# A change to a kernel

A Trainium2 kernel in Tile for eight cores. Each change is traced through the code before it is run; then its result is given, and at the end why.

## The inputs

From the reference program:

~~~python
kernel_name = 'mk_audio_tower_d1_tok_audfeat768_r4_4eade9'
~~~

The reference program's inputs, by name, type and shape, before any split over the cores:

~~~text
x: bfloat16 [128, 125, 192]
L0_tok_gamma: bfloat16 [192]
L0_tok_beta: bfloat16 [192]
L0_tok_w: bfloat16 [192]
L0_tok_b: bfloat16 [1]
L0_attn_w_qkv: bfloat16 [192, 2304]
L0_attn_w_out: bfloat16 [768, 192]
L0_attn_b_out: bfloat16 [192]
L0_ffn_shared_gate: bfloat16 [192, 384]
L0_ffn_shared_up: bfloat16 [192, 384]
L0_ffn_shared_down: bfloat16 [384, 192]
L0_ffn_routed_gate: bfloat16 [3, 192, 384]
L0_ffn_routed_up: bfloat16 [3, 192, 384]
L0_ffn_routed_down: bfloat16 [3, 384, 192]
L0_ffn_router_w: bfloat16 [192, 3]
L0_ffn_routing_bias: bfloat16 [3]
~~~

## The kernel

This version passes the check below.

~~~python
import numpy as np
import ml_dtypes
from contextlib import ExitStack
import concourse.bass as bass
import concourse.tile as tile
from concourse import mybir
BF = mybir.dt.bfloat16
F32 = mybir.dt.float32
I32 = mybir.dt.int32
ACT = mybir.ActivationFunctionType
ALU = mybir.AluOpType
AX = mybir.AxisListType
ET = mybir.EngineType
NB, NT, KP, D = 16, 125, 87, 192
H, DH, E, I = 12, 64, 3, 384
HP = H // 2
INNER = H * DH
BS = [4, 4, 4, 4]
NG = len(BS)
OB = [sum(BS[:g]) for g in range(NG)]
MB = max(BS)
PM = 116
def gt(g):
    return BS[g] * KP
def nch(g):
    return -(-gt(g) // PM)
def cn(g):
    return -(-gt(g) // nch(g))
def c0(g, c):
    return min(c * cn(g), gt(g) - cn(g))
EPS = 1e-5
BIG = 1e26
TAB = "exp_and_others"
TAB0 = "natural_log_exp_and_others"
def input_shard_spec():
    return {"x": (("core_a", "core_b", "hbm"), None, None)}
def kernel(tc, ins, outs):
    nc = tc.nc
    out = outs[0]
    x = ins["x"]
    ident_np = np.eye(128, dtype=np.float32).astype(ml_dtypes.bfloat16)
    iota_np = np.broadcast_to(np.arange(KP, dtype=np.float32), (128, KP)).astype(ml_dtypes.bfloat16)
    cb_np = np.concatenate([ident_np, iota_np], axis=1)
    tri_np = np.where(np.arange(NT)[None, :] < np.arange(128)[:, None], -1e-30, 0.0).astype(np.float32)
    cb_d = nc.inline_tensor(np.ascontiguousarray(cb_np), name="cbf")
    tri_d = nc.inline_tensor(tri_np, name="ctri")
    with ExitStack() as es:
        cp = es.enter_context(tc.sbuf_pool(name="const", bufs=1))
        wk = es.enter_context(tc.sbuf_pool(name="work", bufs=2))
        pp = es.enter_context(tc.psum_pool(name="ps", bufs=8))
        es.enter_context(tc.manual_schedule(engines={ET.PE, ET.Activation, ET.DVE, ET.Pool}))
        TT = nc.vector.tensor_tensor
        STT = nc.vector.scalar_tensor_tensor
        TS = nc.vector.tensor_scalar
        MM = nc.tensor.matmul
        def ps(dtype=F32):
            return pp.tile([128, 512 if dtype == F32 else 1024], dtype, name="bank", tag="bank")
        dma = nc.sync.dma_start
        cb = cp.tile([128, 128 + KP], BF, name="cb")
        tri = cp.tile([128, NT], F32, name="tri")
        x_sb = cp.tile([128, NB, D], BF, name="x_sb")
        gb = cp.tile([128, 3, D], BF, name="gb")
        b0 = cp.tile([128, 1], BF, name="b0")
        xv = x[:, :, :].rearrange("b n d -> n b d")
        def load_x(g):
            dma(out=x_sb[:NT, OB[g]:OB[g] + BS[g], :], in_=xv[:, OB[g]:OB[g] + BS[g], :])
        load_x(0)
        dma(out=gb[:, 0, :], in_=ins["L0_tok_gamma"][:].partition_broadcast(128))
        dma(out=gb[:, 1, :], in_=ins["L0_tok_w"][:].partition_broadcast(128))
        dma(out=cb[:, :], in_=cb_d[:, :])
        dma(out=tri[:, :], in_=tri_d[:, :])
        dma(out=gb[:, 2, :], in_=ins["L0_tok_beta"][:].partition_broadcast(128))
        dma(out=b0[:, :], in_=ins["L0_tok_b"][:].partition_broadcast(128))
        load_x(1)
        wqkv = cp.tile([128, 2, 3 * INNER], BF, name="wqkv")
        dma(out=wqkv[:, 0, :], in_=ins["L0_attn_w_qkv"][0:128, :])
        dma(out=wqkv[64:128, 1, :], in_=ins["L0_attn_w_qkv"][128:192, :])
        load_x(2)
        load_x(3)
        ident = cb[:, 0:128]
        iota = cb[:, 128:128 + KP]
        dma(out=x_sb[NT:NT + 1, :, :], in_=ins["L0_attn_b_out"][:].partition_broadcast(NB).unsqueeze(0))
        wo = cp.tile([128, HP, D], BF, name="wo")
        dma(out=wo[:, :, :], in_=ins["L0_attn_w_out"][:, :].rearrange("(a p) d -> p a d", p=128))
        rw = cp.tile([128, 3, E], BF, name="rw")
        rwd = ins["L0_ffn_router_w"]
        dma(out=rw[:, 0, :], in_=rwd[0:128, :])
        dma(out=rw[0:64, 1, :], in_=rwd[128:192, :])
        dma(out=rw[64:128, 1, :], in_=rwd[0:64, :])
        dma(out=rw[:, 2, :], in_=rwd[64:192, :])
        rb = cp.tile([128, E], BF, name="rb")
        dma(out=rb[:, :], in_=ins["L0_ffn_routing_bias"][:].partition_broadcast(128))
        wgu = cp.tile([128, 2, 2, 4, I], BF, name="wgu")
        for j, nm in enumerate(("gate", "up")):
            s = ins["L0_ffn_shared_" + nm]
            r = ins["L0_ffn_routed_" + nm]
            dma(out=wgu[:, 0, j, 0, :], in_=s[0:128, :])
            dma(out=wgu[0:64, 1, j, 0, :], in_=s[128:192, :])
            dma(out=wgu[:, 0, j, 1:4, :], in_=r[:, 0:128, :].rearrange("e k i -> k e i"))
            dma(out=wgu[0:64, 1, j, 1:4, :], in_=r[:, 128:192, :].rearrange("e k i -> k e i"))
        wd = cp.tile([128, 4, 3, D], BF, name="wd")
        dma(out=wd[:, 0, :, :], in_=ins["L0_ffn_shared_down"][:, :].rearrange("(a p) d -> p a d", p=128))
        dma(out=wd[:, 1:4, :, :].rearrange("p e a d -> p (e a) d"),
            in_=ins["L0_ffn_routed_down"][:, :, :].rearrange("e (a p) d -> p (e a) d", p=128))
        ones = cp.tile([128, 1], BF, name="ones")
        P = cp.tile([128, NB, 2 * PM + KP], BF, name="P")
        V1 = [cp.tile([128, MB, H, DH + 1], BF, name=f"V{i}") for i in range(2)]
        zz = cp.tile([128, NB, H], F32, name="zz")
        am = cp.tile([128, 4], F32, name="am")
        fl = cp.tile([128, 1], F32, name="fl")
        epst = cp.tile([128, 1], F32, name="epst")
        nc.gpsimd.memset(epst[:, :], EPS)
        mhalf = cp.tile([128, MB], F32, name="mhalf")
        nmr = cp.tile([128, NB], F32, name="nmr")
        nc.gpsimd.memset(mhalf[:, :], -0.5)
        nc.gpsimd.memset(P[96:128, 0:BS[0], PM:PM + KP], 1.0)
        nc.vector.memset(wqkv[0:64, 1, :], 0.0)
        nc.vector.memset(V1[0][:, :, :, DH:], 1.0)
        nc.vector.memset(P[:, :, 0:PM], 0.0)
        nc.gpsimd.memset(P[96:128, OB[1]:OB[2], PM:PM + KP], 1.0)
        nc.gpsimd.memset(V1[1][:, :, :, DH:], 1.0)
        nc.gpsimd.memset(ones[:, :], 1.0)
        nc.gpsimd.memset(fl[:, :], 0.0)
        nc.gpsimd.memset(P[:, 0:OB[1], PM + KP:], 0.0)
        nc.gpsimd.memset(P[96:128, OB[2]:, PM:PM + KP], 1.0)
        def fills():
            nc.gpsimd.memset(P[:, OB[1]:, PM + KP:], 0.0)
            nc.gpsimd.memset(wgu[64:128, 1, :, :, :].bitcast(F32), 0.0)
        nc.scalar.preload_act_table_set(TAB0)
        gw = cp.tile([128, D], F32, name="gw")
        junk = cp.tile([128, 2, D], F32, name="junk")
        gsum = cp.tile([128, 1], F32, name="gsum")
        bsum = cp.tile([128, 1], F32, name="bsum")
        csum = cp.tile([128, 1], F32, name="csum")
        xn = cp.tile([128, NB, D], BF, name="xn")
        rank = cp.tile([128, NB], F32, name="rank")
        sc = cp.tile([128, NB], F32, name="sc")
        rstd = cp.tile([128, NB], F32, name="rstd")
        mv = cp.tile([128, NB, 2], F32, name="mv")
        G = [dict() for _ in range(NG)]
        MC = max(nch(g) for g in range(NG))
        def rsqrt(o, var, tmp):
            nc.gpsimd.tensor_scalar(out=tmp, in0=var, scalar1=EPS, scalar2=None, op0=ALU.add)
            nc.gpsimd.tensor_tensor(out=o, in0=tmp, in1=mhalf[:o.shape[0], 0:o.shape[1]], op=ALU.pow)
        ticks = [0]
        due = {}
        def defer(d, f):
            due.setdefault(ticks[0] + d, []).append(f)
        def run(fs):
            for f in fs:
                ticks[0] += 1
                for q in due.pop(ticks[0], []):
                    q()
                f()
        def chain(fs, first=1, per=1):
            for i, f in enumerate(fs):
                defer(first + i // per, f)
        def flush():
            while due:
                ticks[0] += 1
                for q in due.pop(ticks[0], []):
                    q()
        def sel_a(g, per=1):
            bs = range(OB[g], OB[g] + BS[g])
            gs = slice(OB[g], OB[g] + BS[g])
            nb = BS[g]
            n = NT
            dot = wk.tile([128, MB], F32, name="dot")
            st = wk.tile([128, MB, 6], F32, name="st")
            t = wk.tile([128, 6, MB], F32, name="tsm")
            ib = wk.tile([128, MB], I32, name="ib")
            s3 = wk.tile([128, 3, MB], BF, name="s3")
            G[g]["s3"] = s3
            mean, var = mv[:n, gs, 0], mv[:n, gs, 1]
            y, y2, a, u, r, v = (t[:n, i, 0:nb] for i in range(6))
            def bn(i):
                nc.vector.bn_stats(out=st[:n, i, :], in_=x_sb[:n, bs[i], :])
            def ag(i):
                nc.vector.bn_aggr(out=mv[:n, bs[i], :], in_=st[:n, i, :])
            def dt(i):
                STT(out=junk[:n, i % 2], in0=x_sb[:n, bs[i], :], scalar=1.0, in1=gw[:n], op0=ALU.mult, op1=ALU.mult,
                    accum_out=dot[:n, i:i + 1])
            def acts():
                nc.scalar.activation(out=v, in_=var, func=ACT.Ln, bias=epst[:n, 0:1])
                nc.scalar.activation(out=y, in_=v, func=ACT.Exp, scale=-0.5)
            def sq():
                TT(out=y2, in0=y, in1=y, op=ALU.mult)
            def vy():
                STT(out=a, in0=var, scalar=EPS, in1=y2, op0=ALU.add, op1=ALU.mult)
            def wf():
                TS(out=a, in0=a, scalar1=-0.5, scalar2=1.5, op0=ALU.mult, op1=ALU.add)
            def yw():
                TT(out=y, in0=y, in1=a, op=ALU.mult)
            def shift():
                TS(out=ib[:n, 0:nb], in0=v.bitcast(I32), scalar1=1, scalar2=None, op0=ALU.arith_shift_right)
            def magic():
                TS(out=y.bitcast(I32), in0=ib[:n, 0:nb], scalar1=-1, scalar2=0x5f375a86, op0=ALU.mult, op1=ALU.add)
            def ve():
                TS(out=v, in0=var, scalar1=EPS, scalar2=None, op0=ALU.add)
            def cen():
                STT(out=u, in0=mean, scalar=gsum[:n, 0:1], in1=dot[:n, 0:nb], op0=ALU.mult, op1=ALU.add)
            def uy():
                TT(out=u, in0=u, in1=y, op=ALU.mult)
            def fin():
                TT(out=r, in0=u, in1=a, op=ALU.mult)
            def rs():
                TT(out=rstd[:n, gs], in0=y, in1=a, op=ALU.mult)
            def nm():
                STT(out=nmr[:n, gs], in0=mean, scalar=-1.0, in1=rstd[:n, gs], op0=ALU.mult, op1=ALU.mult)
            def sc1():
                TS(out=s3[:n, 0, 0:nb], in0=r, scalar1=csum[:n, 0:1], scalar2=None, op0=ALU.add)
                TS(out=sc[:n, gs], in0=r, scalar1=csum[:n, 0:1], scalar2=None, op0=ALU.add)
            def sc2():
                TT(out=s3[:n, 1, 0:nb], in0=sc[:n, gs], in1=s3[:n, 0, 0:nb], op=ALU.subtract)
                TT(out=v, in0=sc[:n, gs], in1=s3[:n, 0, 0:nb], op=ALU.subtract)
            def sc3():
                TT(out=s3[:n, 2, 0:nb], in0=v, in1=s3[:n, 1, 0:nb], op=ALU.subtract)
            def norm():
                for b in bs:
                    if g == 0:
                        nc.scalar.activation(out=xn[:n, b, :], in_=x_sb[:n, b, :], func=ACT.Identity,
                                             scale=rstd[:n, b:b + 1], bias=nmr[:n, b:b + 1])
                    else:
                        nc.gpsimd.tensor_scalar(out=xn[:n, b, :], in0=x_sb[:n, b, :], scalar1=rstd[:n, b:b + 1],
                                                scalar2=nmr[:n, b:b + 1], op0=ALU.mult, op1=ALU.add)
            def weights():
                STT(out=gw[:], in0=gb[:, 0, :], scalar=1.0, in1=gb[:, 1, :], op0=ALU.mult, op1=ALU.mult, accum_out=gsum[:])
            def bias():
                STT(out=junk[:, 0], in0=gb[:, 2, :], scalar=1.0, in1=gb[:, 1, :], op0=ALU.mult, op1=ALU.mult,
                    accum_out=bsum[:])
                TS(out=gsum[:], in0=gsum[:], scalar1=-1.0, scalar2=None, op0=ALU.mult)
            def both(*f):
                return lambda: [q() for q in f]
            B = lambda i: (lambda: bn(i))
            A = lambda i: (lambda: ag(i))
            T = lambda i: (lambda: dt(i))
            stats = [B(0)] + [both(B(i), A(i - 1)) for i in range(1, nb)]
            if g == 0:
                fs = stats + [weights, A(nb - 1), acts, bias, T(0), lambda: TT(out=csum[:], in0=bsum[:], in1=b0[:], op=ALU.add),
                              T(1), sq, T(2), vy, *([T(3)] if nb > 3 else []), wf, cen, rs, uy, nm, fin, norm, sc1, sc2, sc3]
                for f in fs:
                    f()
                return
            fs = stats + [both(A(nb - 1), T(0)), T(1)]
            if g == 1:
                fs += [both(acts, lambda: nc.scalar.preload_act_table_set(TAB))] + [T(i) for i in range(2, nb)]
            else:
                fs += [both(ve, T(2))] + [T(i) for i in range(3, nb)] + [shift, magic, sq, vy, wf, yw, cen, sq, vy, wf, yw]
            fs += [both(sq, cen), vy, both(wf, uy), both(rs, fin), nm, both(sc1, norm), sc2, sc3]
            chain(fs, per=per)
        def sel_b(g):
            bs = range(OB[g], OB[g] + BS[g])
            n = NT
            s3 = G[g]["s3"]
            sr = [ps() for _ in range(-(-BS[g] // 4))]
            row = lambda i: sr[i // 4][:n, (i % 4) * n:(i % 4 + 1) * n]
            for i, b in enumerate(bs):
                for k in range(3):
                    MM(row(i), lhsT=s3[:n, k, i:i + 1].to_broadcast([n, n]), rhs=ident[:n, :n], start=(k == 0), stop=(k == 2))
            jk = wk.tile([128, 2, NT], BF, name="jk")
            def rk(b, i):
                STT(out=jk[:n, i % 2], in0=row(i), scalar=sc[:n, b:b + 1], in1=tri[:n],
                    op0=ALU.subtract, op1=ALU.is_gt, accum_out=rank[:n, b:b + 1])
            def oh(b):
                TS(out=P[:n, b, PM:PM + KP], in0=iota[:n], scalar1=rank[:n, b:b + 1], scalar2=None, op0=ALU.is_equal)
            for i, b in enumerate(bs):
                rk(b, i)
                if i > 0:
                    oh(b - 1)
            oh(bs[-1])
        def sel_c(g):
            n = NT
            T = gt(g)
            G[g]["xnT"] = xnT = wk.tile([128, 2, MB * KP], BF, name="xnT")
            for k in range(2):
                gx = ps()
                for i in range(BS[g]):
                    b = OB[g] + i
                    MM(gx[:, i * KP:(i + 1) * KP], lhsT=xn[:n, b, k * 64:k * 64 + 128], rhs=P[:n, b, PM:PM + KP],
                       start=True, stop=True)
                if k == 0 or g > 0:
                    nc.scalar.copy(out=xnT[:, k, 0:T], in_=gx[:, 0:T])
                else:
                    nc.vector.tensor_copy(out=xnT[:, k, 0:T], in_=gx[:, 0:T])
        def alloc_qkv(g):
            G[g]["qT"] = wk.tile([128, HP, MB * KP], BF, name="qT")
            G[g]["kT"] = wk.tile([128, HP, MB * KP], BF, name="kT")
            G[g]["oT"] = wk.tile([128, HP, MB * KP], BF, name="oT")
        def qk_unit(g, p):
            xnT = G[g]["xnT"]
            T = gt(g)
            for j in range(2):
                t = ps()
                e0 = j * INNER + p * 128
                for k in range(2):
                    MM(t[:, 0:T], lhsT=wqkv[:, k, e0:e0 + 128], rhs=xnT[:, k, 0:T], start=(k == 0), stop=(k == 1))
                if j == 0:
                    nc.scalar.copy(out=G[g]["qT"][:, p, 0:T], in_=t[:, 0:T])
                else:
                    (nc.scalar.copy if p % 2 else nc.vector.tensor_copy)(out=G[g]["kT"][:, p, 0:T], in_=t[:, 0:T])
        def v_unit(g, b):
            xnT = G[g]["xnT"]
            bs = slice(b * KP, (b + 1) * KP)
            for j in range(2):
                t = ps()
                e0 = 2 * INNER + j * 384
                for k in range(2):
                    MM(t[:KP, 0:384], lhsT=xnT[:, k, bs], rhs=wqkv[:, k, e0:e0 + 384], start=(k == 0), stop=(k == 1))
                nc.scalar.copy(out=V1[g % 2][:KP, b, j * 6:(j + 1) * 6, 0:DH],
                               in_=t[:KP, 0:384].rearrange("p (h d) -> p h d", h=6))
        def qkv_units(g):
            alloc_qkv(g)
            return [lambda p=p: qk_unit(g, p) for p in range(HP)] + [lambda b=b: v_unit(g, b) for b in range(BS[g])]
        def at_r(g, u, mx=False):
            qT, kT = G[g]["qT"], G[g]["kT"]
            b, hf = divmod(u, 2)
            bs = slice(b * KP, (b + 1) * KP)
            w = 3 * KP
            def scores(T, a, bb, start):
                for j in range(3):
                    for par in range(2):
                        r = slice(par * 64, par * 64 + 64)
                        MM(T[par][:KP, j * KP:(j + 1) * KP], lhsT=a[r, hf * 3 + j, bs], rhs=bb[r, hf * 3 + j, bs],
                           start=start, stop=True, skip_group_check=not start)
            if mx:
                S = [ps(), ps()]
                scores(S, qT, kT, True)
                nm = wk.tile([128, 2, 3], BF, name="nm", bufs=1)
                for par in range(2):
                    nc.vector.tensor_reduce(out=nm[:KP, par], in_=S[par][:KP, 0:w].rearrange("p (j m) -> p j m", j=3),
                                            axis=AX.X, op=ALU.max, negate=True)
            T = [ps(), ps()]
            if mx:
                for par in range(2):
                    for j in range(3):
                        MM(T[par][:KP, j * KP:(j + 1) * KP], lhsT=nm[:KP, par, j:j + 1].to_broadcast([KP, KP]),
                           rhs=ident[:KP, :KP], start=(j == 0), stop=False, skip_group_check=True)
            scores(T, kT, qT, not mx)
            at = wk.tile([128, 2, w], BF, name="at", bufs=4)
            for par in range(2):
                nc.scalar.activation(out=at[:KP, par, :], in_=T[par][:KP, 0:w], func=ACT.Exp, scale=DH ** -0.5)
            G[g]["at", u] = at
        def at_c(g, u):
            at = G[g]["at", u]
            b, hf = divmod(u, 2)
            O = ps()
            for j in range(3):
                for par in range(2):
                    i = 2 * j + par
                    MM(O[:KP, i * (DH + 1):(i + 1) * (DH + 1)], lhsT=at[:KP, par, j * KP:(j + 1) * KP],
                       rhs=V1[g % 2][:KP, b, hf * 6 + i, :], start=True, stop=True)
            if hf == 0:
                G[g]["o", b] = wk.tile([128, H, DH], BF, name="o", bufs=3)
            Ov = O[:KP, 0:6 * (DH + 1)].rearrange("p (h d) -> p h d", h=6)
            hs = slice(hf * 6, hf * 6 + 6)
            z = zz[:KP, OB[g] + b, hs]
            nc.vector.reciprocal(out=z, in_=Ov[:, :, DH])
            ob = G[g]["o", b]
            defer(1, lambda: TT(out=ob[:KP, hs, :], in0=Ov[:, :, 0:DH], in1=z.unsqueeze(2).to_broadcast([KP, 6, DH]), op=ALU.mult))
        def at_x(g, b):
            o = G[g]["o", b]
            tp = ps(BF)
            for p in range(HP):
                nc.tensor.transpose(tp[:, p * 88:p * 88 + KP], in_=o[:KP, 2 * p:2 * p + 2, :].rearrange("p h d -> p (h d)"),
                                    identity=ident[:KP, :KP])
            nc.scalar.copy(out=G[g]["oT"][:, :, b * KP:(b + 1) * KP], in_=tp[:, 0:HP * 88].rearrange("p (a n) -> p a n", a=HP)[:, :, 0:KP])
        def alloc_ffn(g):
            G[g]["h"] = wk.tile([128, MC, D], F32, name="h")
            G[g]["hn"] = wk.tile([128, MC, 2 * D], BF, name="hn")
            G[g]["hnT"] = wk.tile([128, 3, MB * KP], BF, name="hnT")
            G[g]["lp"] = None
        def wout(g, c):
            n = cn(g)
            hp = ps()
            hs = hp[:n, 0:D]
            t0 = c0(g, c)
            bl = list(range(t0 // KP, (t0 + n - 1) // KP + 1))
            for i, b in enumerate(bl):
                o = PM + t0 - b * KP
                MM(hs, lhsT=P[:NT + 1, OB[g] + b, o:o + n], rhs=x_sb[:NT + 1, OB[g] + b, :], start=(i == 0), stop=False)
            for p in range(HP):
                MM(hs, lhsT=G[g]["oT"][:, p, t0:t0 + n], rhs=wo[:, p, :], start=False, stop=(p == HP - 1))
            st = wk.tile([128, 6], F32, name="st2")
            nc.vector.bn_stats(out=st[:n, :], in_=hs)
            nc.scalar.copy(out=G[g]["h"][:n, c, :], in_=hs)
            m2 = wk.tile([128, 4], F32, name="m2", bufs=3)
            def stat():
                nc.vector.bn_aggr(out=m2[:n, 0:2], in_=st[:n, :])
                rsqrt(m2[:n, 2:3], m2[:n, 1:2], m2[:n, 3:4])
            G[g]["m2", c] = m2
            chain([stat, lambda: None, lambda: None, lambda: ln_a(g, c), lambda: ln_b(g, c)])
        def ln_a(g, c):
            n = cn(g)
            h, m2 = G[g]["h"], G[g]["m2", c]
            hf = wk.tile([128, D], F32, name="hf", bufs=3)
            for o in (hf[:n, :], G[g]["hn"][:n, c, 0:D]):
                TS(out=o, in0=h[:n, c, :], scalar1=m2[:n, 0:1], scalar2=m2[:n, 2:3], op0=ALU.subtract, op1=ALU.mult)
            G[g]["hf", c] = hf
        def ln_b(g, c):
            n = cn(g)
            hn, hf = G[g]["hn"], G[g]["hf", c]
            nc.gpsimd.tensor_tensor(out=hn[:n, c, D:], in0=hf[:n], in1=hn[:n, c, 0:D], op=ALU.subtract)
        def tr(g, c):
            n = cn(g)
            hn, hnT = G[g]["hn"], G[g]["hnT"]
            tp = ps(BF)
            for k in range(3):
                nc.tensor.transpose(tp[:, k * PM:k * PM + n], in_=hn[:n, c, k * 128:(k + 1) * 128], identity=ident[:n, :n])
            nc.scalar.copy(out=hnT[:, :, c0(g, c):c0(g, c) + n], in_=tp[:, 0:3 * PM].rearrange("p (k n) -> p k n", k=3)[:, :, 0:n])
        def router(g):
            n = cn(g)
            NCH = nch(g)
            hnT = G[g]["hnT"]
            lp = ps()
            for c in range(NCH):
                for k in range(3):
                    MM(lp[:n, c * E:(c + 1) * E], lhsT=hnT[:, k, c0(g, c):c0(g, c) + n], rhs=rw[:, k, :],
                       start=(k == 0), stop=(k == 2))
            r = wk.tile([128, 4, MC, E], F32, name="r")[:, :, 0:NCH, :]
            m = wk.tile([128, 2, MC, 1], F32, name="m")[:, :, 0:NCH, :]
            TT(out=r[:n, 0], in0=lp[:n, 0:NCH * E].rearrange("p (c e) -> p c e", c=NCH),
               in1=rb[:n].unsqueeze(1).to_broadcast([n, NCH, E]), op=ALU.add)
            nc.scalar.activation(out=r[:n, 1], in_=r[:n, 0], func=ACT.Exp, scale=-1.0)
            G[g]["cw"] = cw = wk.tile([128, MC, E], F32, name="cw")[:, 0:NCH, :]
            kp = r[:n, 2]
            chain([
                lambda: TS(out=r[:n, 1], in0=r[:n, 1], scalar1=1.0, scalar2=None, op0=ALU.add),
                lambda: nc.vector.reciprocal(out=r[:n, 0], in_=r[:n, 1]),
                lambda: nc.vector.tensor_reduce(out=m[:n, 0], in_=r[:n, 0], axis=AX.X, op=ALU.min),
                lambda: TT(out=r[:n, 1], in0=r[:n, 0], in1=m[:n, 0].to_broadcast([n, NCH, E]), op=ALU.not_equal),
                lambda: TT(out=m[:n, 1], in0=r[:n, 1, :, 1:2], in1=r[:n, 1, :, 2:3], op=ALU.mult),
                lambda: (TS(out=kp[:, :, 0:1], in0=m[:n, 1], scalar1=-1.0, scalar2=1.0, op0=ALU.mult, op1=ALU.add),
                         STT(out=kp[:, :, 1:2], in0=m[:n, 1], scalar=1.0, in1=r[:n, 1, :, 2:3], op0=ALU.add, op1=ALU.subtract),
                         nc.vector.tensor_copy(out=kp[:, :, 2:3], in_=r[:n, 1, :, 2:3])),
                lambda: TT(out=r[:n, 1], in0=kp, in1=r[:n, 0], op=ALU.mult),
                lambda: nc.vector.tensor_reduce(out=m[:n, 0], in_=r[:n, 1], axis=AX.X, op=ALU.add),
                lambda: nc.vector.reciprocal(out=m[:n, 1], in_=m[:n, 0]),
                lambda: TS(out=r[:n, 3], in0=r[:n, 1], scalar1=0.5, scalar2=None, op0=ALU.mult),
                lambda: TT(out=cw[:n], in0=r[:n, 3], in1=m[:n, 1].to_broadcast([n, NCH, E]), op=ALU.mult)])
        def gu_units(g):
            G[g]["hT"] = hT = wk.tile([128, 4, 3, MB * KP], BF, name="hT")
            T = gt(g)
            hnT = G[g]["hnT"]
            def unit(e, it):
                q = []
                for j in range(2):
                    q.append(ps())
                    for k in range(2):
                        MM(q[j][:, 0:T], lhsT=wgu[:, k, j, e, it * 128:(it + 1) * 128], rhs=hnT[:, k, 0:T],
                           start=(k == 0), stop=(k == 1))
                th = wk.tile([128, MB * KP], F32, name="th", bufs=3)
                sg = wk.tile([128, MB * KP], BF, name="sg", bufs=3)
                nc.scalar.activation(out=th[:, 0:T], in_=q[0][:, 0:T], func=ACT.Tanh, scale=0.5)
                pool = (0, 2, 1)[it] if e == 3 else (0, 2, 2)[it]
                if pool:
                    us = wk.tile([128, MB * KP], BF, name="us", bufs=3)
                    nc.scalar.copy(out=us[:, 0:T], in_=q[1][:, 0:T])
                def fin():
                    if pool == 2:
                        nc.gpsimd.tensor_tensor(out=hT[:, e, it, 0:T], in0=us[:, 0:T], in1=sg[:, 0:T], op=ALU.mult)
                    elif pool:
                        TT(out=hT[:, e, it, 0:T], in0=us[:, 0:T], in1=sg[:, 0:T], op=ALU.mult)
                    else:
                        TT(out=hT[:, e, it, 0:T], in0=q[1][:, 0:T], in1=sg[:, 0:T], op=ALU.mult)
                defer(1, lambda: STT(out=sg[:, 0:T], in0=th[:, 0:T], scalar=1.0, in1=q[0][:, 0:T], op0=ALU.add, op1=ALU.mult))
                defer(2, fin)
            return [lambda e=e, it=it: unit(e, it) for e in range(4) for it in range(3)]
        def dn_units(g, last=False):
            hT, h, cw = G[g]["hT"], G[g]["h"], G[g]["cw"]
            n = cn(g)
            y = wk.tile([128, MC, D + 2], BF, name="y")
            def unit(c):
                dn = [ps(), ps()]
                for e in range(4):
                    for it in range(3):
                        MM(dn[e // 2][:n, (e % 2) * D:(e % 2 + 1) * D], lhsT=hT[:, e, it, c0(g, c):c0(g, c) + n],
                           rhs=wd[:, e, it, :], start=(it == 0), stop=(it == 2))
                a = wk.tile([128, D], F32, name="a", bufs=4)
                def acc(e):
                    STT(out=(y[:n, c, 0:D] if e == 3 else a[:n]), in0=dn[e // 2][:n, (e % 2) * D:(e % 2 + 1) * D],
                        scalar=(cw[:n, c, e - 1:e] if e else 0.5), in1=(a[:n] if e else h[:n, c, :]),
                        op0=ALU.mult, op1=ALU.add)
                acc(0)
                if last:
                    for e in range(1, 4):
                        acc(e)
                else:
                    for e in range(1, 4):
                        defer(e, lambda e=e: acc(e))
            us = [lambda c=c: unit(c) for c in range(nch(g))]
            if last:
                return send3(g, y, us)
            return us + [lambda: defer(4, lambda: send(g, y))]
        def flag(y):
            zf = zz[:KP].rearrange("p b h -> p (b h)")
            nc.vector.tensor_reduce(out=am[:KP, 0:1], in_=zf, axis=AX.X, op=ALU.max)
            nc.vector.tensor_reduce(out=am[:KP, 1:2], in_=zf, axis=AX.X, op=ALU.min)
            TS(out=am[:KP, 2:3], in0=am[:KP, 0:1], scalar1=BIG, scalar2=None, op0=ALU.is_lt)
            TS(out=am[:KP, 3:4], in0=am[:KP, 1:2], scalar1=1.0 / BIG, scalar2=None, op0=ALU.is_gt)
            TT(out=am[:KP, 2:3], in0=am[:KP, 2:3], in1=am[:KP, 3:4], op=ALU.mult)
            TS(out=fl[:KP], in0=am[:KP, 2:3], scalar1=-1.0, scalar2=1.0, op0=ALU.mult, op1=ALU.add)
            nc.vector.tensor_copy(out=y[:PM, 0, D:], in_=fl[:PM].to_broadcast([PM, 2]))
        ov = out[:, :, :].rearrange("b k d -> (b k) d").rearrange("(r t) d -> t r d", r=8)
        def store(g, c, ev):
            s = c * cn(g) - c0(g, c)
            t0 = OB[g] * KP + c0(g, c)
            dma(out=ov[t0 + s:t0 + cn(g)], in_=ev[s:cn(g), :, 0:D])
        def send(g, y):
            ev = [wk.tile([128, 8, D + 2], BF, name=f"ev{c}") for c in range(nch(g))]
            es2 = ExitStack()
            cc = es2.enter_context(tc.collective(replica_groups=[list(range(8))],
                                                 shared_outs=[e[:cn(g), :, 0:D] for e in ev], sems=1))
            (recv,) = cc.sems
            inc = 0
            for c in range(nch(g)):
                inc += cc.remote_dma_broadcast_einops(ev[c][:cn(g), :, 0:D], y[:cn(g), c, 0:D], remote_sem=recv,
                                                      repeat="R p f -> S p R f")
            def rest():
                cc.wait_inc(recv, inc, acquire=[e[:cn(g), :, 0:D] for e in ev])
                es2.close()
                for c in range(nch(g)):
                    store(g, c, ev[c])
            defer(8, rest)
        def send3(g, y, us):
            ev = G[g]["ev"] = [wk.tile([128, 8, D + 2], BF, name=f"ev{c}") for c in range(nch(g))]
            es2 = ExitStack()
            w = [D + 2] + [D] * nch(g)
            cc = []
            def first():
                flag(y)
                cc.append(es2.enter_context(tc.collective(replica_groups=[list(range(8))],
                                                          shared_outs=[ev[c][:cn(g), :, 0:w[c]] for c in range(nch(g))], sems=nch(g))))
            def one(c):
                us[c]()
                cc[0].remote_dma_broadcast_einops(ev[c][:cn(g), :, 0:w[c]], y[:cn(g), c, 0:w[c]], remote_sem=cc[0].sems[c],
                                                  repeat="R p f -> S p R f")
            def last():
                for c in range(nch(g)):
                    cc[0].wait_inc(cc[0].sems[c], 16, acquire=[ev[c][:cn(g), :, 0:w[c]]])
                    store(g, c, ev[c])
                es2.close()
            return [first] + [lambda c=c: one(c) for c in range(nch(g))] + [last]
        def tail_steps(g, mx=False):
            alloc_ffn(g)
            R = lambda u: at_r(g, u, mx)
            C = lambda u: at_c(g, u)
            X = lambda b: at_x(g, b)
            W = lambda c: wout(g, c)
            Tr = lambda c: tr(g, c)
            nu = 2 * BS[g]
            nk = nch(g)
            need = lambda c: (c0(g, c) + cn(g) - 1) // KP
            seq = [[(R, 0), (R, 1)]]
            done = -1
            wd_ = 0
            for u in range(nu):
                st = [(C, u)]
                if u + 2 < nu:
                    st.append((R, u + 2))
                if u >= 3 and u % 2 == 1:
                    st.insert(0, (X, u // 2 - 1))
                    done = u // 2 - 1
                elif wd_ < nk and need(wd_) <= done:
                    st.insert(0, (W, wd_))
                    wd_ += 1
                seq.append(st)
            seq.append([])
            seq.append([(X, BS[g] - 1)])
            td = 0
            for c in range(wd_):
                if td < wd_ - 1:
                    pass
            while wd_ < nk:
                seq.append([(Tr, td)] if td < wd_ - 1 else [])
                td += bool(seq[-1])
                seq.append([(W, wd_)])
                wd_ += 1
            while td < nk:
                left = nk - td
                seq += ([[], [], []] if left == 1 else [[]]) + [[(Tr, td)]]
                td += 1
            seq.append([(lambda _: router(g), 0)])
            def step(st):
                for f, a in st:
                    f(a)
            return [lambda st=st: step(st) for st in seq]
        def merge(a, b):
            na, nb = len(a), len(b)
            j = 0
            r = []
            for i, f in enumerate(a):
                r.append(f)
                while j < nb and (j + 1) * na <= (i + 1) * nb:
                    r.append(b[j])
                    j += 1
            return r + b[j:]
        sel_a(0)
        sel_b(0)
        sel_c(0)
        q0 = qkv_units(0)
        run([lambda: sel_a(1, 2)] + q0[:7] + [lambda: None, lambda: sel_b(1)] + q0[7:] + [lambda: sel_c(1), fills])
        for g in range(NG):
            pre = [lambda: sel_a(g + 2, 2 if g == 0 else 1)] if g + 2 < NG else []
            mid = [lambda: sel_b(g + 2)] if g + 2 < NG else []
            post = [lambda: sel_c(g + 2)] if g + 2 < NG else []
            gu = gu_units(g - 1) if g > 0 else []
            dn = dn_units(g - 1) if g > 0 else []
            qk = qkv_units(g + 1) if g + 1 < NG else [lambda: None] * 4
            fill = pre + gu + qk[:3] + dn + qk[3:8] + mid + qk[8:] + post
            run(merge(tail_steps(g), fill))
        run(gu_units(NG - 1) + [lambda: None] * 2)
        run(dn_units(NG - 1, True))
        flush()
        bp = ps()
        MM(bp[:1, 0:8], lhsT=ones[:cn(NG - 1), 0:1], rhs=G[NG - 1]["ev"][0][:cn(NG - 1), :, D:D + 1].rearrange("p r o -> p (r o)"),
           start=True, stop=True)
        bad = cp.tile([1, 1], mybir.dt.int32, name="bad")
        nbf = cp.tile([1, 1], F32, name="nbf")
        nc.vector.tensor_reduce(out=nbf[:], in_=bp[:1, 0:8], axis=AX.X, op=ALU.add)
        nc.vector.tensor_copy(out=bad[:], in_=nbf[:])
        nbad = nc.values_load(bad[:1, :1], min_val=0, max_val=8 * 128)
        with tc.If(nbad > 0):
            for g in range(NG):
                sel_c(g)
                for stage in (qkv_units, lambda g: merge(tail_steps(g, True), [lambda: None] * 40), gu_units, dn_units):
                    run(stage(g))
                    flush()
~~~

## The check

Each version is built for the chip and then run in the instruction-level simulator with its race detector on. The run must end, and the outputs must be finite and agree with the reference within bounds. A version can fail by a data race, a semaphore race, a deadlock, NaN or inf, wrong values, a read of memory that it has not written, or a refusal by the build. The simulator fills memory that was never written with NaN and refuses most reads of bytes that still belong to an earlier tile. Tile gives a tile its slot at its first write; tiles of one tag take their slots in the order in which the code first writes them, while other ready work may be reordered; a deadlock over slots is found when the kernel is built. The race detector takes semaphore waits and drains, with what follows from them, as order. Queue order serves between TensorE's matmuls and transposes, except in the row-tile case below; on another engine it does not order a compute instruction's write after an earlier compute instruction's read, whatever the distance. It also counts as data races, when nothing orders them, two engines on one PSUM bank and 32-partition quadrant, reads included; two matmuls from different row tiles of one tiling mode into one bank and quadrant; and two Pool instructions in which different Q7 cores both read or both write the same 16 partitions, the cores being counted from each operand's start partition. A wait on an engine's compute instruction covers its earlier compute instructions. Most reads of SBUF or PSUM bytes last written under another tensor's name are refused, padding included.

## Change 1, to the kernel above

~~~diff
--- before.py
+++ after.py
@@ -15,7 +15,7 @@
 H, DH, E, I = 12, 64, 3, 384
 HP = H // 2
 INNER = H * DH
-BS = [4, 4, 4, 4]
+BS = [3, 4, 5, 4]
 NG = len(BS)
 OB = [sum(BS[:g]) for g in range(NG)]
 MB = max(BS)
~~~

### Trace

1. There is one hunk: `BS = [4, 4, 4, 4]` becomes `[3, 4, 5, 4]`. It moves OB to 0, 3, 7, 12 and MB to 5. gt becomes 261, 348, 435, 348; nch 3, 3, 4, 3; cn 87, 116, 109, 116; MC 4. It touches every MB/MC-sized tile, a new tag `ev3`, a second bank in `sel_b(2)`, and the lengths of the merged lists.

2. Bank widths. Group 2 writes `t[:, 0:T]` with T = 435 fp32, or 1740 bytes, inside one 2 KiB bank. In `sel_b`, `sr` gets ceil(5/4) = 2 tiles, and row 4 is `sr[1][:125, 0:125]`, so no row passes column 500.

3. Chunks of group 2: c0 = 0, 109, 218, min(327, 326) = 326. Column 326 is therefore computed twice. Does the output repeat or lose a row? `s = c * cn(g) - c0(g, c)` is 1 for c = 3, so the store writes `ev[1:109]` to rows 327..434. Chunk 2 ends at 326, so the rows are complete. In `hnT`, column 326 is rewritten with the same token's value, by the same engine, under tracked dependencies.

4. `wout` window `o = PM + t0 - b * KP`. For c = 3, b = 3 gives 181..290 and b = 4 gives 94..203, within the width of 319. The memsets use 0:3, 3:7 and 7: for the ones row, and 0:3 and 3: for the right padding, so all 16 batches are covered. Group 0 has one batch per chunk and o = 116.

5. Transposes with n = 109 or 87: the Trainium skill's PSUM page says 2-byte transposes write two slots at a time and an odd count zeroes the next half-word. Starts are k*116, which is even, and the spilled slot k*116+109 lies in the gap that `[:, :, 0:n]` skips.

6. Does `sel_b` still follow its chain? `sel_a(1, 2)`: 17 entries, last at +9; `sel_b(1)` is 9 ticks later, and due work runs before `f()`, so it is just in time. `sel_a(2, 2)`: 5+1+1+1+2+11+8 = 29 entries, last at +15. Tail 0 has 20 steps and fill 0 has 13; `sel_a` follows tail index 1 and `sel_b` follows index 15, a distance of 14+9 = 23 ticks. `sel_a(3)`: 27 entries; 25 fills plus over ten tail steps separate it from `sel_b(3)`.

7. Group 0 in `sel_a`: T(0), T(1), T(2), and T(3) is dropped by `if nb > 3`; `A(nb - 1)` is A(2). Every `dot[:, 0:3]` column is written before `cen`.

8. Does `tr` precede `ln_b` at +5? Group 0: W1 index 10, Tr1 index 14, with 3 fills between, gives 7 ticks. Group 2 (24 steps, 26 fills): W0 7, W1 9, Tr0 13, W2 14, Tr1 15, W3 16, Tr2 18, Tr3 22; W2 to Tr2 is four tail steps plus at least four fills. W needs batches 1, 2, 3, 4, and each follows its X.

9. PSUM holding: a deferred `dn[1]` lives three ticks. A heavy tail step takes 4 banks and another dn unit 2, so six follow it; two heavy tails would be needed to press further, but dn fills in group 3 (22 steps, 21 fills) sit around index 15 and later, where steps take at most one bank.

10. Send of group 2: the lambda comes after unit 3 and defers 4, so acc(3) at +3 is traced earlier. `rest` falls near tick 10 of the final 14-entry gu run, before `send3` opens its collective. `inc` sums four broadcasts, so the wait follows the count. Whether the broadcast helper minds 87 or 109 partitions is not printed.

11. Space: const is about 72 KB (V1 15,600). Work: q/k/oT 31,320; hT 20,880; ev 4×6,208 = 24,832; h and hn 12,288; th/sg/us 10,440; the rest about 28 KB, so about 128 KB. The total near 201,000 bytes is below about 212,800 by more than 11 KB.

12. Router with NCH = 3 and MC = 4 slices `[:, :, 0:NCH, :]` and reads only written entries. The flag uses group 3, still cn = 116, and `zz` is written for all 16 batches.

13. No fault was found. The riskiest new access is the overlapped last chunk, closed by `ev[s:cn(g), :, 0:D]`; the remaining risk is the unseen broadcast builder with odd partition counts. The forecast is a pass.

Verdict before the run: it passes the check (chance of passing: 79 in 100).

### Result

The version passed the check.

## Why change 1 passed

A near version read memory that it had not written, or went out of bounds:

~~~text
concourse.bass_interp.WorkerFailure: Worker process crashed during simulation: 1 (exit code 1), 2 (exit code 1), 3 (exit code 1), 4 (exit code 1), 5 (exit code 1), 6 (exit code 1), 7 (exit code 1), 8 (exit code 1)
Worker 1 raised RuntimeError: Attempt to read data for sbuf tensor s3_249 (id: 49) accessed memory that's uninitialized
(The other workers' errors are in this exception's `raised`, and on stderr.)
~~~

From that version to this one:

~~~diff
--- before.py
+++ after.py
@@ -16,5 +16,5 @@
 HP = H // 2
 INNER = H * DH
-BS = [3, 5, 5, 3]
+BS = [3, 4, 5, 4]
 NG = len(BS)
 OB = [sum(BS[:g]) for g in range(NG)]
~~~

The tightest place is the row scores of group 1. `sel_a(1, 2)` queues its steps with `chain(fs, per=per)`, two per tick, and `sel_b(1)` reads `lhsT=s3[:n, k, i:i + 1]` for k = 0, 1, 2.

In `run([lambda: sel_a(1, 2)] + q0[:7] + [lambda: None, lambda: sel_b(1)]`, the first lambda is tick 1 and `sel_b(1)` is tick 10. With four batches there are 4+1+1+1+2+8 = 17 entries. The last, `sc3`, has offset 1 + 16//2 = 9 and so falls due at tick 10. `for q in due.pop(ticks[0], []):` runs it before `f()`, so there is no slack.

In the near version `BS[1]` is 5. That gives 5+1+1+1+3+8 = 19 entries; `sc2` still falls at tick 10, but `sc3` falls at tick 11. `sel_b(1)` then reads plane 2 of `s3` before its write is issued, which fits "sbuf tensor s3_249 … uninitialized". The message does not name the group, but by the same count only group 1 is late: in the near version the `sc3` of group 2 falls due 15 ticks after its `sel_a` and its reader comes after 22, and the `sc3` of group 3 falls due after 25 and its reader comes after 45. The five-batch group 2 is in both versions. The rule comes from the code: a deferred write must be issued before its reader.

On a chip. No chip run of this version is shown, and a pass in the simulator leaves that open.

The trace in hindsight. The forecast was right. Step 6 decided it: "17 entries, last at +9" and "just in time" recount correctly, and name the exact margin that the near version loses. Step 13 names the overlapped last chunk as the riskiest access, while step 6's zero-slack order is the place the near run broke. Step 10's doubt about the broadcast with 87 or 109 partitions rested on builder code not printed; the pass settles it for the check. Step 9's bank argument follows the dn fills of group 3 only; the pass settles that this build found no slot deadlock.

To carry over. When a change to batch group sizes lengthens a deferred chain, recount its entries, divide by the entries per tick, and compare the last due tick with the tick of the first reader at its fixed place in the list.
